# Graph layer and top-2 mixture-of-experts feed-forward on normalised tokens

A Trainium2 kernel in raw Bass, and a series of changes to it. Each change is traced through the code, then its result is given.

The kernel walks a software pipeline of steps, unrolled by eight. Each step with a token tile left normalises one 128-token tile, stores it as a hi/lo F16 record, forms router and graph products on PE, and writes the tile's initial output rows from `xin`. Every four tiles, dve picks the top two experts. Pool scatters the records into per-expert regions of `records`, and dve lists the 256-row tiles that are ready. About `LAG` steps behind, sp loads a listed row tile. PE, act and dve run its expert's two matrix products and Gelu, and pool gathers the old output rows and scatters the sums back. Counted semaphores order every hand-over between engines, and between dependent instructions on dve.

## The inputs

The reference program's inputs, by name, type and shape:

~~~text
x: float32 [128, 128, 256]
adj: float32 [128, 128]
L0_gnn_b: float32 [128]
L0_ffn_Wr: float32 [256, 8]
L0_ffn_br: float32 [8]
L0_ffn_W1: float32 [8, 256, 1024]
L0_ffn_b1: float32 [8, 1024]
L0_ffn_W2: float32 [8, 1024, 256]
L0_ffn_b2: float32 [8, 256]
~~~

## The kernel

This version passes the check below. Parts that the changes do not touch are left out, as marked.

~~~python
from contextlib import ExitStack
import numpy as np
import concourse.bass as bass
from concourse import mybir
F32, F16, I32, U16 = mybir.dt.float32, mybir.dt.float16, mybir.dt.int32, mybir.dt.uint16
ALU = mybir.AluOpType
ACT = mybir.ActivationFunctionType
AX = mybir.AxisListType
P = 128
GRAPHS, NODES, D, DFF, E, K = 128, 128, 256, 1024, 8, 2
TOKENS = GRAPHS * NODES
EPS = 1e-5
CAP = int(np.ceil(1.25 * TOKENS * K / E))
GROUP = 4
NG = GRAPHS // GROUP
SLOTS = 2 * P
NF = TOKENS * K // SLOTS + E - 1
DC, FC = D // P, DFF // P
RTILES = TOKENS // SLOTS + 1
REGION = RTILES * SLOTS
EMPTY_TILE = E * RTILES
ROW = 2 * D + 2 * E + 2
COL_W, COL_TOK = 2 * D, 2 * D + 2 * E
ENTRY_BITS = 7
DEFAULT = (E - 1) * 128 + EMPTY_TILE - (E - 1) * RTILES
XS, WS, HS = 2.0**11, 2.0**8, 2.0**6
LAG = 20
STEPS = NF + LAG + 3
UNROLL = 8
class Step:
    def __init__(self, i, u, reg=None, turns=1):
        self.i, self.u, self.reg = i, u, reg
        self.first = UNROLL * u + i
        self.last = self.first + UNROLL * (turns - 1)
    def at(self, off, limit):
        a, b = (0 <= t - off < limit for t in (self.first, self.last))
        assert a == b
        return a
    def later(self, off, n):
        a, b = (t - off >= n for t in (self.first, self.last))
        assert a == b
        return a
    def val(self, off=0, div=1, mult=1, plus=0):
        base = mult * ((self.first - off) // div) + plus
        return base if self.reg is None else self.reg * (UNROLL // div * mult) + base
    def slot(self, off, n):
        return (self.i - off) % n
def steps(eng, body):
    def run(u0, u1):
        for u in range(u0, u1):
            for i in range(UNROLL):
                if UNROLL * u + i < STEPS:
                    body(Step(i, u))
    def loop(u0, u1):
        with eng.Fori(0, u1 - u0) as reg:
            for i in range(UNROLL):
                body(Step(i, u0, reg, u1 - u0))
    full = (LAG + 3) // UNROLL + 1
    drain = GRAPHS // UNROLL
    run(0, full)
    loop(full, drain - 1)
    run(drain - 1, STEPS // UNROLL + 1)
def build(nc, x, adj, gnn_b, Wr, br, W1, b1, W2, b2, out):
    x_rows = x.rearrange("b p c -> (b p) c")
    out_rows = out.rearrange("b p c -> (b p) c")
    out_words = out_rows.bitcast(I32)
    records = nc.dram_tensor("records", [(EMPTY_TILE + 1) * SLOTS, ROW], U16, kind="Internal").ap()
    with ExitStack() as ctx:
        def sb(name, shape, dt):
            return ctx.enter_context(nc.sbuf_tensor(name, shape, dt))
        def sem(name):
            return ctx.enter_context(nc.semaphore(name))
        w_all = sb("w_all", [P, E, 4, DC * DFF], F16)
        b1_col = sb("b1_col", [P, E * FC], F32)
        b2_bc = sb("b2_bc", [P, E, D], F32)
        hidden = sb("hidden", [P, 2, 2, FC * SLOTS], F16)
        stage = hidden[:].bitcast(F32).rearrange("p a b c -> p a (b c)")
        h32 = sb("h32", [P, 2, 2 * SLOTS], F32)
        rows = sb("rows", [P, 2, 2, ROW], U16)
        xt = sb("xt", [P, 2, 2, 2 * SLOTS], F16)
        tok = sb("tok", [P, 4, 2], I32)
        wsel = sb("wsel", [P, 4, 2], F32)
        old = sb("old", [P, 2, 2, D], F32)
        res = sb("res", [P, 2, 2, D], F32)
        xin = sb("xin", [P, 8, D], F32)
        xs = sb("xs", [P, 2, D], F32)
        rec = sb("rec", [P, 8, ROW], U16)
        xta = sb("xta", [P, 2, 4 * P], F16)
        stats = sb("stats", [P, 4, 6], F32)
        mv = sb("mv", [P, 4, 2], F32)
        var_eps = sb("var_eps", [P, 2], F32)
        minus_half = sb("minus_half", [P, 1], F32)
        rstd = sb("rstd", [P, 4], F32)
        amax = sb("amax", [P, 3], F32)
        ident = sb("ident", [P, P], F16)
        identf = sb("identf", [P, P], F32)
        before = sb("before", [P, P], F16)
        beforef = sb("beforef", [E, E], F32)
        ones = sb("ones", [P, P], F16)
        onesf = sb("onesf", [E, E], F32)
        iota_i = sb("iota_i", [P, 1 + NF], I32)
        rank = sb("rank", [P, E], F32)
        region_row = sb("region_row", [P, E], F32)
        entry_no = sb("entry_no", [E, NF], F32)
        entry_base = sb("entry_base", [E, 1], F32)
        tok_no = sb("tok_no", [P, GROUP], F32)
        pad_rec = sb("pad_rec", [P, ROW], U16)
        adj_in = sb("adj_in", [P, P], F32)
        adj_t = sb("adj_t", [P, 2, P], F16)
        wr_in = sb("wr_in", [P, DC, E], F32)
        wr16 = sb("wr16", [P, DC, 2 * E], F16)
        br_bc = sb("br_bc", [P, E], F32)
        gb_col = sb("gb_col", [P, 1], F32)
        lg = sb("lg", [P, GROUP, 2 * E], F32)
        r = {n: sb("r_" + n, [P, GROUP, E], F32) for n in (
            "L", "eq", "rk", "oh1", "L2", "oh2", "D", "E", "W", "pos", "keep", "v1", "v2")}
# ... lines 117 to 130 left out
        ps1 = [ctx.enter_context(nc.psum_tensor(f"ps1_{k}", [P, 2 * SLOTS], F32)) for k in range(4)]
        psy = ctx.enter_context(nc.psum_tensor("psy", [P, 2, D], F32))
        ps_xt = ctx.enter_context(nc.psum_tensor("ps_xt", [P, 2, 2 * SLOTS], F16))
        psa = ctx.enter_context(nc.psum_tensor("psa", [P, 512], F32))
# ... lines 135 to 137 left out
        pss = ctx.enter_context(nc.psum_tensor("pss", [P, 512], F32))
# ... lines 139 to 197 left out
        def table(t, st, off, n=1):
            return t[0:1, bass.DynSlice(st.val(off), n)] if st.reg is not None else t[0:1, st.val(off):st.val(off) + n]
        def load_expert(eng, st, off):
            return eng.value_load(table(expert_t, st, off), min_val=0, max_val=E - 1)
        def wait_alone(eng, semaphore, value):
            eng.wait_ge(semaphore, value)
            eng.sem_inc(waits_alone[eng.engine], 1)
        def min_list(st, off):
            return NG - 1 if st.later(off, GROUP * (NG - 2)) else st.val(off, GROUP, 1, 1)
        @block.sync
        def _(sp):
            def x_load(st, off):
                pair = st.slot(off, 8) // 2
                src = x_rows.rearrange("(t p) c -> p t c", p=P)
                t0 = st.val(off)
                tiles = src[:, bass.DynSlice(t0, 2), :] if st.reg is not None else src[:, t0:t0 + 2, :]
                sp.dma_start(xin[:, 2 * pair:2 * pair + 2, :], tiles).then_inc(x_in[pair], 16)
            def w_load(k):
                if k >= 2:
                    sp.wait_ge(w_hi, k - 1)
                    sp.wait_ge(w_lo, k - 1)
                src = (W1, W2)[k % 2][k // 2].rearrange("(c p) f -> p c f", p=P)
                c = (DC, FC)[k % 2]
                sp.dma_start(stage[:, k % 2, :].rearrange("p (c f) -> p c f", c=c), src).then_inc(w_in[k % 2], 16)
# ... lines 222 to 227 left out
            sp.dma_start(h32[0:E * FC, 0, 0:P], b1.rearrange("e (c p) -> (e c) p", p=P)).then_inc(const_in, 16)
            sp.dma_start(b2_bc[:], b2.rearrange("(a e) d -> a e d", a=1).broadcast_to([P, E, D])).then_inc(const_in, 16)
            sp.wait_ge(pool_set, 4)
            for h in range(2):
                r0 = EMPTY_TILE * SLOTS + h * P
                sp.dma_start(records[r0:r0 + P, :], pad_rec[:]).then_inc(empty_out, 16)
            def body(st):
                if st.reg is None and st.first < 2 * E:
                    w_load(st.first)
                off = LAG - 2
                if st.at(off, NF):
                    if st.slot(off, 4) == 0:
                        m = (st.first - off) // GROUP
                        if st.later(off, GROUP * (NG - 2)):
                            if st.first - off == GROUP * (NG - 2):
                                sp.wait_ge(list_done, NG - 1)
                                sp.wait_ge(pads_out, 16 * 2 * E)
                                sp.wait_ge(empty_out, 32)
                        else:
                            sp.wait_ge(list_done, st.val(off, GROUP, 1, 1))
                            for k in range(GROUP):
                                sp.wait_ge(scattered[st.slot(off - 2 * GROUP, 8) + k],
                                           st.val(off - 2 * GROUP, 8, 32, 32))
                    if st.later(off, 2):
                        sp.wait_ge(xt_psum, st.val(off, plus=-1))
                        sp.wait_ge(meta_done, st.val(off, plus=-1))
                    q = sp.value_load(table(rowtile_t, st, off), min_val=0, max_val=EMPTY_TILE)
                    src = records.rearrange("(n h p) c -> n p h c", h=2, p=P)[bass.DynSlice(q, 1)]
                    slot = st.slot(off, 2)
                    sp.dma_start(rows[:, slot], src.rearrange("n p h c -> p (n h) c")).then_inc(rows_in[slot], 16)
                if st.i % 2 == 0 and st.at(-4, GRAPHS):
                    if st.later(4, 0):
                        for k in range(2):
                            sp.wait_ge(init_out[st.slot(4, 4) + k], st.val(4, 4, 16, 16))
                    x_load(st, -4)
                if st.at(1, GRAPHS):
                    sp.wait_ge(init_done, st.val(0))
                    src = xin[:, st.slot(1, 8), :]
                    dst = out_rows.rearrange("(t p) c -> t p c", p=P)
                    t0 = st.val(1)
                    dst = dst[bass.DynSlice(t0, 1)].rearrange("t p c -> (t p) c") if st.reg is not None else dst[t0]
                    sp.dma_start(dst, src).then_inc(init_out[st.slot(1, 4)], 16)
                if st.reg is None and st.first == GRAPHS + 2:
                    sp.wait_ge(counts_done, 1)
                    for e in range(E):
                        n = sp.value_load(count_t[0:1, e:e + 1], min_val=0, max_val=TOKENS)
                        for h in range(2):
                            dst = records[bass.DynSlice(n + (e * REGION + h * P), P), :]
                            sp.dma_start(dst, pad_rec[:]).then_inc(pads_out, 16)
            steps(sp, body)
            for k in range(2):
                sp.wait_ge(added[k], 32 * ((NF + 1 - k) // 2))
        @block.gpsimd
        def _(pool):
            pool.memset(ident[:], 0.0)
            pool.memset(identf[:], 0.0)
            pool.memset(before[:], 1.0)
            pool.memset(pad_rec[:], 0)
            pool.memset(minus_half[:], -0.5)
            pool.memset(beforef[:], 1.0)
            pool.memset(onesf[:], 1.0)
            pool.memset(ones[:], 1.0)
            pool.memset(old[:], 0.0).then_inc(pool_set, 1)
            pool.wait_ge(pool_set, 1)
            pool.affine_select(out=ident[:], in_=ident[:], compare_op=ALU.not_equal, fill=1.0, base=0,
                               pattern=[[-1, P]], channel_multiplier=1)
            pool.affine_select(out=identf[:], in_=identf[:], compare_op=ALU.not_equal, fill=1.0, base=0,
# ... lines 295 to 299 left out
            pool.iota(iota_i[:, 0:1], pattern=[[0, 1]], base=0, channel_multiplier=1)
            pool.iota(iota_i[:, 1:1 + NF], pattern=[[1, NF]], base=0, channel_multiplier=0).then_inc(pool_set, 1)
            pool.memset(pad_rec[:, COL_TOK:ROW].bitcast(I32), TOKENS).then_inc(pool_set, 1)
            def inverse_deviation(st, off):
                slot = st.slot(off, 4)
                wait_alone(pool, stats_done, st.val(off, plus=1))
                two = st.slot(off, 2)
                pool.tensor_scalar(var_eps[:, two:two + 1], mv[:, slot, 1:2], EPS, None, ALU.add).then_inc(var_done, 1)
                pool.wait_ge(var_done, st.val(off, plus=1))
                pool.tensor_tensor(rstd[:, slot:slot + 1], var_eps[:, two:two + 1], minus_half[:], ALU.pow).then_inc(rstd_done, 1)
            def records_out(st, off, par):
                slot = st.slot(off, 8)
                for k in range(K):
                    pool.indirect_dma_start(
                        out=records, out_offset=bass.IndirectOffsetOnAxis(
                            ap=dest[:, par, k, slot % GROUP:slot % GROUP + 1], axis=0),
                        in_=rec[:, slot, :], in_offset=None).then_inc(scattered[slot], 16)
            def body(st):
                off = LAG + 2
                if st.at(off, NF):
                    slot = st.slot(off, 2)
                    wait_alone(pool, res_done, st.val(off, plus=1))
                    for h in range(2):
                        pool.indirect_dma_start(
                            out=out_rows, out_offset=bass.IndirectOffsetOnAxis(
                                ap=tok[:, st.slot(off, 4), h:h + 1], axis=0),
                            in_=res[:, slot, h, :], in_offset=None,
                            bounds_check=TOKENS - 1, oob_is_err=False).then_inc(added[slot], 16)
                if st.i % 4 >= 2:
                    first = st.i % 4 * 2 - 4
                    goff = GROUP + st.i % 4 - first
                    if st.at(goff, GRAPHS):
                        if first == 0:
                            wait_alone(pool, routed, st.val(goff, GROUP, 1, 1))
                        records_out(st, goff, st.slot(goff, 8) // GROUP)
                        records_out(st, goff - 1, st.slot(goff, 8) // GROUP)
                off = LAG + 1
                if st.at(off, NF):
                    slot = st.slot(off, 2)
                    wait_alone(pool, meta_done, st.val(off, plus=1))
                    if st.later(off, 1):
                        wait_alone(pool, added[1 - slot], st.val(off + 1, 2, 32, 32))
                    if st.slot(off, 4) == 0 and not st.later(off, GROUP * (NG - 2)):
                        for k in range(4):
                            wait_alone(pool, init_out[k], st.val(off - 2 * GROUP, GROUP, 16, 16))
                    for h in range(2):
                        pool.indirect_dma_start(
                            out=old[:, slot, h, :].bitcast(I32), out_offset=None, in_=out_words,
                            in_offset=bass.IndirectOffsetOnAxis(ap=tok[:, st.slot(off, 4), h:h + 1], axis=0),
                            bounds_check=TOKENS - 1, oob_is_err=False).then_inc(old_in[slot], 16)
                if st.at(-3, GRAPHS):
                    inverse_deviation(st, -3)
            for t in range(3):
                inverse_deviation(Step(t, 0), 0)
            steps(pool, body)
        @block.scalar
        def _(act):
            act.wait_ge(pe_set, 1)
            act.activation(adj_t[:, 0, :], ps1[0][:, 0:P], ACT.Copy, scale=WS)
            act.activation(b1_col[:], ps1[1][:, 0:E * FC], ACT.Copy).then_inc(act_set, 1)
            def body(st):
                if st.reg is None and st.first < 2 * E:
                    k = st.first
                    act.wait_ge(w_in[k % 2], 16 * (k // 2 + 1))
                    act.activation(w_all[:, k // 2, 2 * (k % 2), :], stage[:, k % 2, :], ACT.Copy,
                                   scale=WS).then_inc(w_hi, 1)
                off = LAG
                if st.at(off, NF):
                    e = load_expert(act, st, off)
                    for c in range(FC):
                        if c % 2 == 0:
                            act.wait_ge(h_psum, st.val(off, 1, FC, c + 2))
                        if c % 2 == 0 and (st.later(off, 1) or c >= 4):
                            act.wait_ge(h_done, st.val(off, 1, FC // 2, c // 2 - 1))
                        act.activation(h32[:, c // 2 % 2, c % 2 * SLOTS:(c % 2 + 1) * SLOTS],
                                       ps1[c // 2][:, c % 2 * SLOTS:(c % 2 + 1) * SLOTS], ACT.Gelu,
                                       bias=b1_col[:, bass.DynSlice(e * FC + c, 1)],
                                       scale=1 / (XS * WS)).then_inc(gelu_done, 1)
                off = LAG - 1
                if st.at(off, NF):
                    act.wait_ge(xt_psum, st.val(off, plus=1))
                    if st.later(off, 2):
                        act.wait_ge(h_psum, st.val(off, 1, FC, -FC))
                    act.activation(xt[:, st.slot(off, 2)], ps_xt[:], ACT.Copy).then_inc(xt_done, 1)
                if st.at(0, GRAPHS):
                    act.wait_ge(xta_psum, st.val(0, plus=1))
                    if st.later(0, 2):
                        act.wait_ge(gnn_done, st.val(0, plus=-1))
                    act.activation(xta[:, st.slot(0, 2), :], ps_xta, ACT.Copy).then_inc(xta_done, 1)
                if st.i % GROUP == 0 and st.at(GROUP, GRAPHS):
                    act.wait_ge(diff_done, st.val(GROUP, GROUP, 1, 1))
                    if st.later(GROUP, GROUP):
                        act.wait_ge(routed, st.val(GROUP, GROUP))
                    act.activation(r["E"][:], r["D"][:], ACT.Exp).then_inc(exp_done, 1)
            steps(act, body)
        @block.vector
        def _(dve):
            links = [0]
            def link(ins):
                links[0] += 1
                ins.then_inc(dve_set, 1)
                dve.wait_ge(dve_set, links[0])
            def do_stats(st, off):
                pair = st.slot(off, 8) // 2
                dve.wait_ge(x_in[pair], st.val(off, 8, 16, 16))
                dve.bn_stats(stats[:, st.slot(off, 4), :], xin[:, st.slot(off, 8), :]).then_inc(stats_mid, 1)
                wait_alone(dve, stats_mid, st.val(off, plus=1))
                dve.bn_aggr(mv[:, st.slot(off, 4), :], stats[:, st.slot(off, 4), :]).then_inc(stats_done, 1)
            def do_xs(st, off):
                slot = st.slot(off, 4)
                dve.wait_ge(rstd_done, st.val(off, plus=1))
                dve.tensor_scalar(xs[:, st.slot(off, 2), :], xin[:, st.slot(off, 8), :], mv[:, slot, 0:1], rstd[:, slot:slot + 1],
                                  ALU.subtract, ALU.mult).then_inc(xs_done, 1)
            def do_rec_hi(st, off):
                slot = st.slot(off, 8)
                if st.later(off, 8):
                    dve.wait_ge(scattered[slot], st.val(off, 8, 32))
                dve.wait_ge(xs_done, st.val(off, plus=1))
                dve.tensor_scalar(rec[:, slot, 0:D].bitcast(F16), xs[:, st.slot(off, 2), :], XS, None, ALU.mult).then_inc(rec_hi, 1)
            def do_rec_lo(st, off):
                slot = st.slot(off, 8)
                dve.wait_ge(rec_hi, st.val(off, plus=1))
                dve.scalar_tensor_tensor(rec[:, slot, D:2 * D].bitcast(F16), xs[:, st.slot(off, 2), :], XS, rec[:, slot, 0:D].bitcast(F16),
                                         ALU.mult, ALU.subtract).then_inc(rec_done, 1)
            for t in range(3):
                do_stats(Step(t, 0), 0)
            dve.wait_ge(pool_set, 4)
            dve.memset(count[:], 0.0)
            dve.memset(chosen[:], 0.0)
            dve.memset(entries[:], 0.0)
            dve.memset(ev[:], 0.0)
            dve.tensor_scalar(rank[:], iota_i[:, 1:1 + E], -1.0, float(E), ALU.mult, ALU.add)
# ... lines 432 to 437 left out
            dve.scalar_tensor_tensor(wr16[:, :, E:2 * E], wr_in[:], WS, wr16[:, :, 0:E], ALU.mult, ALU.subtract)
            dve.tensor_copy(s["a"][:, 0:1], iota_i[:, 0:1])
            dve.wait_ge(act_set, 1)
            link(dve.scalar_tensor_tensor(adj_t[:, 1, :], ps1[0][:, 0:P], WS, adj_t[:, 0, :], ALU.mult, ALU.subtract))
            link(dve.tensor_scalar(tok_no[:], tok_no[:], s["a"][:, 0:1], None, ALU.add))
            setup_links = links[0]
            do_xs(Step(0, 0), 0)
            do_rec_hi(Step(0, 0), 0)
            do_rec_lo(Step(0, 0), 0)
            TOP, REST, FULL, NEW = 13, 17, 5, 6
            PER_GROUP = TOP + REST + FULL + NEW
            class Chain:
                def __init__(self, st, off, start):
                    self.st, self.off, self.start, self.k = st, off, start, 0
                def __call__(self, ins):
                    self.k += 1
                    ins.then_inc(chain, 1)
                    dve.wait_ge(chain, self.st.val(self.off, GROUP, PER_GROUP, self.start + self.k))
            def bc(a):
                return a[:, :, None].broadcast_to([P, GROUP, E])
            def over_tiles(a):
                return a[:, None, :].broadcast_to([P, GROUP, E])
            def top(link, values, m, rk, onehot):
                link(dve.tensor_reduce(s[m][:], values[:], AX.X, ALU.max))
                link(dve.tensor_tensor(r["eq"][:], values[:], bc(s[m]), ALU.is_equal))
                link(dve.tensor_tensor(r["rk"][:], r["eq"][:], over_tiles(rank), ALU.mult))
                link(dve.tensor_reduce(s[rk][:], r["rk"][:], AX.X, ALU.max))
                link(dve.tensor_tensor(onehot[:], r["rk"][:], bc(s[rk]), ALU.is_equal))
            def route_top(st, off):
# ... lines 467 to 469 left out
                link(dve.tensor_tensor(r["L"][:], r["L"][:], over_tiles(br_bc), ALU.add))
                top(link, r["L"], "m1", "r1", r["oh1"])
                dve.tensor_tensor(r["D"][:], r["L"][:], bc(s["m1"]), ALU.subtract).then_inc(diff_done, 1)
                link(dve.scalar_tensor_tensor(r["L2"][:], r["oh1"][:], -1e30, r["L"][:], ALU.mult, ALU.add))
                top(link, r["L2"], "m2", "r2", r["oh2"])
                if st.later(off, GROUP):
                    dve.wait_ge(pos_done, st.val(off, GROUP))
                dve.tensor_tensor(chosen[:, 0:GROUP, :], r["oh1"][:], r["oh2"][:], ALU.add).then_inc(chosen_done, 1)
                dve.wait_ge(chosen_done, st.val(off, GROUP, 1, 1))
                assert link.k == TOP
            def route_rest(st, off):
                link = Chain(st, off, TOP)
                par = st.slot(off, 8) // GROUP
                recs = rec[:, GROUP * par:GROUP * par + GROUP, :]
                dve.wait_ge(exp_done, st.val(off, GROUP, 1, 1))
                link(dve.tensor_reduce(s["a"][:], r["E"][:], AX.X, ALU.add))
                link(dve.reciprocal(s["b"][:], s["a"][:]))
                link(dve.tensor_tensor(r["W"][:], r["E"][:], bc(s["b"]), ALU.mult))
                link(dve.tensor_tensor(r["W"][:], r["W"][:], chosen[:, 0:GROUP, :], ALU.mult))
                link(dve.tensor_reduce(s["a"][:], r["W"][:], AX.X, ALU.add))
                link(dve.tensor_scalar(s["a"][:], s["a"][:], 1e-9, None, ALU.add))
                link(dve.reciprocal(s["b"][:], s["a"][:]))
                link(dve.tensor_tensor(r["W"][:], r["W"][:], bc(s["b"]), ALU.mult))
                dve.wait_ge(pos_done, st.val(off, GROUP, 1, 1))
                link(dve.tensor_tensor(r["pos"][:], ps_pos[:, 0:GROUP, :], over_tiles(count), ALU.add))
                dve.tensor_tensor(count[:], count[:], ps_pos[:, GROUP, :], ALU.add).then_inc(pos_read, 1)
                link(dve.tensor_scalar(r["keep"][:], r["pos"][:], float(CAP), None, ALU.is_lt))
                link(dve.tensor_tensor(r["W"][:], r["W"][:], r["keep"][:], ALU.mult))
                link(dve.tensor_reduce(s["a"][:], r["W"][:], AX.X, ALU.add))
                link(dve.tensor_scalar(s["a"][:], s["a"][:], 1e-9, None, ALU.add))
                link(dve.reciprocal(s["b"][:], s["a"][:]))
                link(dve.tensor_tensor(r["pos"][:], r["pos"][:], over_tiles(region_row), ALU.add))
                dve.tensor_tensor(recs[:, :, COL_W:COL_TOK].bitcast(F32), r["W"][:], bc(s["b"]), ALU.mult)
                dve.tensor_copy(recs[:, :, COL_TOK:ROW].bitcast(I32), tok_no[:][:, :, None])
                dve.tensor_tensor(r["v1"][:], r["oh1"][:], r["pos"][:], ALU.mult)
                link(dve.tensor_tensor(r["v2"][:], r["oh2"][:], r["pos"][:], ALU.mult))
                dve.tensor_scalar(tok_no[:], tok_no[:], float(GROUP * P), None, ALU.add)
                dve.tensor_reduce(s["c"][:], r["v1"][:], AX.X, ALU.add)
                link(dve.tensor_reduce(s["d"][:], r["v2"][:], AX.X, ALU.add))
                dve.tensor_copy(dest[:, par, 0, :], s["c"][:])
                dve.tensor_copy(dest[:, par, 1, :], s["d"][:]).then_inc(routed, 1)
                dve.wait_ge(routed, st.val(off, GROUP, 1, 1))
                assert link.k == REST
            def full_tiles(link, up):
                link(dve.tensor_tensor(ev_cc[:], count[0:E, :], identf[0:E, 0:E], ALU.mult))
                link(dve.tensor_reduce(ev[:, 5:6], ev_cc[:], AX.X, ALU.add))
                link(dve.tensor_scalar(ev_i[:, 0:1], ev[:, 5:6], float(up), None, ALU.add))
                link(dve.tensor_scalar(ev_i[:, 1:2], ev_i[:, 0:1], 8, None, ALU.logical_shift_right))
                link(dve.tensor_copy(ev[:, 1:2], ev_i[:, 1:2]))
                dve.tensor_tensor(ev[:, 2:3], ev[:, 1:2], ev[:, 0:1], ALU.subtract).then_inc(new_tiles, 1)
            def list_new(link):
                link(dve.tensor_copy(ev[:, 3:4], ps_first))
                link(dve.tensor_tensor(ev[:, 4:5], ev[:, 3:4], ev[:, 2:3], ALU.add))
                link(dve.scalar_tensor_tensor(ev[:, 5:6], ev[:, 0:1], entry_base[:, 0:1], ev[:, 3:4],
                                              ALU.add, ALU.subtract))
                dve.tensor_copy(ev[:, 0:1], ev[:, 1:2])
                link(dve.tensor_scalar(ev_a[:], entry_no[:], ev[:, 3:4], None, ALU.is_ge))
                link(dve.scalar_tensor_tensor(ev_b[:], entry_no[:], ev[:, 4:5], ev_a[:], ALU.is_lt, ALU.mult))
                link(dve.scalar_tensor_tensor(ev_a[:], entry_no[:], ev[:, 5:6], ev_b[:], ALU.add, ALU.mult))
                dve.tensor_tensor(entries[:], entries[:], ev_a[:], ALU.add).then_inc(entries_done, 1)
            def tables(link, window, n):
                def win(t):
                    return t[0:1, window]
                link(dve.tensor_scalar(win(entry_t), ps_list[:, window], float(DEFAULT), None, ALU.add))
                link(dve.tensor_scalar(win(expert_t), win(entry_t), ENTRY_BITS, None, ALU.logical_shift_right))
                dve.scalar_tensor_tensor(win(rowtile_t), win(expert_t), float(RTILES - 128), win(entry_t),
                                         ALU.mult, ALU.add).then_inc(list_done, 1)
            def routing(st):
                part = st.i % GROUP
                if part == 0 and st.at(2 * GROUP, GRAPHS) and st.later(2 * GROUP, 2 * GROUP):
                    dve.wait_ge(list_psum, st.val(2 * GROUP, GROUP, 1, 1))
                    first = st.val(4 * GROUP, GROUP, GROUP)
                    tab = Tables(st)
                    tables(tab, bass.DynSlice(first, GROUP) if st.reg is not None else slice(first, first + GROUP), GROUP)
                if part == 0 and st.at(GROUP, GRAPHS):
                    route_top(st, GROUP)
                if part == 1 and st.at(GROUP + 1, GRAPHS):
                    route_rest(st, GROUP + 1)
                if part == 2 and st.at(GROUP + 2, GRAPHS):
                    if st.later(GROUP + 2, GROUP):
                        dve.wait_ge(entries_done, st.val(GROUP + 2, GROUP))
                    full_tiles(Chain(st, GROUP + 2, TOP + REST), 0)
                if part == 3 and st.at(GROUP + 3, GRAPHS):
                    dve.wait_ge(first_done, st.val(GROUP + 3, GROUP, 1, 1))
                    if st.later(GROUP + 3, GROUP):
                        dve.wait_ge(list_psum, st.val(GROUP + 3, GROUP))
                    list_new(Chain(st, GROUP + 3, TOP + REST + FULL))
                if st.reg is None:
                    fin = lambda ins: (ins.then_inc(dve_set, 1), last.__setitem__(0, last[0] + 1),
                                       dve.wait_ge(dve_set, last[0]))
                    if st.first == GRAPHS + GROUP - 2:
                        dve.tensor_copy(count_t[:], count[0:1, :]).then_inc(counts_done, 1)
                    if st.first == GRAPHS + GROUP + 1:
                        dve.wait_ge(entries_done, NG)
                        full_tiles(fin, SLOTS - 1)
                    if st.first == GRAPHS + GROUP + 2:
                        dve.wait_ge(first_done, NG + 1)
                        dve.wait_ge(list_psum, NG)
                        list_new(fin)
                    if st.first == GRAPHS + GROUP + 3:
                        dve.wait_ge(list_psum, NG + 1)
                        tables(fin, slice(GROUP * (NG - 2), NF), NF - GROUP * (NG - 2))
            last = [setup_links]
            class Tables:
                def __init__(self, st):
                    self.st, self.k = st, 0
                def __call__(self, ins):
                    self.k += 1
                    ins.then_inc(tab_sem, 1)
                    dve.wait_ge(tab_sem, self.st.val(4 * GROUP, GROUP, 2, self.k))
            def body(st):
# ... lines 581 to 585 left out
                if yt:
                    slot = st.slot(off, 2)
                    e = load_expert(dve, st, off)
                    if st.later(off, 2):
                        dve.wait_ge(added[slot], st.val(off, 2, 32))
                    dve.wait_ge(y_psum, st.val(off, plus=1))
                    dve.scalar_tensor_tensor(res[:, slot], psy[:], 1 / (HS * WS),
# ... lines 593 to 596 left out
                if yt:
                    dve.wait_ge(old_in[slot], st.val(off, 2, 32, 32))
                    dve.wait_ge(y_read, st.val(off, plus=1))
                    for h in range(2):
                        ins = dve.scalar_tensor_tensor(res[:, slot, h], res[:, slot, h],
                                                       wsel[:, st.slot(off, 4), h:h + 1], old[:, slot, h],
                                                       ALU.mult, ALU.add)
                    ins.then_inc(res_done, 1)
                if nxt:
                    do_rec_lo(st, -1)
# ... lines 607 to 618 left out
                    def hi(q):
                        dve.wait_ge(gelu_done, st.val(off, 1, FC, 2 * q + 2))
                        if q == 0 and st.later(off, 2):
                            dve.wait_ge(y_psum, st.val(off, plus=-1))
                        if q == 0 and not st.later(off, 2):
                            dve.wait_ge(w_hi, 2 * E)
                        dve.tensor_scalar(hidden[:, par, 0, q * 2 * SLOTS:(q + 1) * 2 * SLOTS], h32[:, q % 2, :],
                                          HS, None, ALU.mult).then_inc(h_hi, 1)
                    def lo(q):
                        dve.wait_ge(h_hi, st.val(off, 1, FC // 2, q + 1))
                        cols = slice(q * 2 * SLOTS, (q + 1) * 2 * SLOTS)
                        dve.scalar_tensor_tensor(hidden[:, par, 1, cols], h32[:, q % 2, :], HS,
                                                 hidden[:, par, 0, cols], ALU.mult, ALU.subtract).then_inc(h_done, 1)
# ... lines 632 to 640 left out
                if st.at(off, NF):
                    slot = st.slot(off, 2)
                    if st.slot(off, 4) == 0:
                        wait_alone(dve, list_done, min_list(st, off))
                    e = load_expert(dve, st, off)
                    dve.wait_ge(rows_in[slot], st.val(off, 2, 16, 16))
# ... lines 647 to 667 left out
        def _(pe):
            pe.wait_ge(const_in, 16 * 6)
            pe.wait_ge(pool_set, 2)
            pe.transpose(ps1[0][:, 0:P], adj_in[:], identf[:])
            pe.transpose(ps1[1][:, 0:E * FC], h32[0:E * FC, 0, 0:P], identf[0:E * FC, 0:E * FC]).then_inc(pe_set, 1)
            pe.wait_ge(dve_set, 2)
            def products(psum, parts):
                for n, (a, b) in enumerate(parts):
                    ins = pe.matmul(psum, a, b, start=n == 0, stop=n == len(parts) - 1)
                return ins
            def routing(st):
                part = st.i % GROUP
                if part == 0 and st.at(2 * GROUP, GRAPHS):
                    wait_alone(pe, entries_done, st.val(2 * GROUP, GROUP, 1, 1))
                    if st.later(2 * GROUP, 3 * GROUP):
                        wait_alone(pe, list_done, st.val(2 * GROUP, GROUP, 1, -2))
                    whole_list()
                if part == 1 and st.at(GROUP + 1, GRAPHS):
                    pe.wait_ge(chosen_done, st.val(GROUP + 1, GROUP, 1, 1))
                    if st.later(GROUP + 1, GROUP):
                        pe.wait_ge(pos_read, st.val(GROUP + 1, GROUP))
                    pe.matmul(ps_pos, before[:], chosen[:], start=True, stop=False)
                    for k in range(GROUP):
                        ins = pe.matmul(ps_pos[:, k + 1:, :], ones[:],
                                        chosen[:, k:k + 1, :].broadcast_to([P, GROUP - k, E]),
                                        start=False, stop=k == GROUP - 1)
                    ins.then_inc(pos_done, 1)
                if part == 3 and st.at(GROUP + 3, GRAPHS):
                    wait_alone(pe, new_tiles, st.val(GROUP + 3, GROUP, 1, 1))
                    first_entries()
                if st.reg is None and st.first == GRAPHS + GROUP + 2:
                    pe.wait_ge(new_tiles, NG + 1)
                    first_entries()
                if st.reg is None and st.first == GRAPHS + GROUP + 3:
                    pe.wait_ge(entries_done, NG + 1)
                    pe.wait_ge(list_done, NG - 2)
                    whole_list()
            def first_entries():
                pe.matmul(ps_first, beforef[:], ev[:, 2:3], start=True, stop=False)
                pe.matmul(ps_first, onesf[:], ev[:, 0:1], start=False, stop=True).then_inc(first_done, 1)
            def whole_list():
                pe.matmul(ps_list, ones[0:E, 0:1], entries[:], start=True, stop=True).then_inc(list_psum, 1)
            def body(st):
                routing(st)
                off = LAG
                if st.at(off, NF):
                    slot = st.slot(off, 2)
                    if st.slot(off, 4) == 0:
                        pe.wait_ge(list_done, min_list(st, off))
                    if st.reg is None and st.first == off:
                        pe.wait_ge(w_hi, 2 * E)
                        pe.wait_ge(w_lo, 2 * E)
                    e = load_expert(pe, st, off)
                    pe.wait_ge(xt_done, st.val(off, plus=1))
                    for c in range(FC):
# ... lines 723 to 725 left out
                        for dc in range(DC):
# ... lines 727 to 729 left out
                            parts += [(wh, xh), (wh, xl), (wl, xh)]
                        products(ps1[c // 2][:, c % 2 * SLOTS:(c % 2 + 1) * SLOTS], parts).then_inc(h_psum, 1)
                off = LAG - 1
                if st.at(off, NF):
# ... lines 734 to 737 left out
                    for h in range(2):
                        for c in range(4):
                            ins = pe.transpose(ps_xt[:, c // 2, (c % 2 * 2 + h) * P:(c % 2 * 2 + h + 1) * P],
                                               rows[:, slot, h, c * P:(c + 1) * P].bitcast(F16), ident[:])
                    ins.then_inc(xt_psum, 1)
                if st.at(0, GRAPHS):
                    pe.wait_ge(rec_done, st.val(0, plus=1))
                    if st.later(0, 1):
                        pe.wait_ge(amax_done, st.val(0))
                    for c in range(4):
                        ins = pe.transpose(ps_xta[:, c * P:(c + 1) * P], rec[:, st.slot(0, 8), c * P:(c + 1) * P].bitcast(F16),
                                           ident[:])
                    ins.then_inc(xta_psum, 1)
                def token_products():
                    if st.at(0, GRAPHS):
                        pe.wait_ge(xta_done, st.val(0, plus=1))
                        slot = st.slot(0, 8)
                        products(ps_lg,
                                 [(xta[:, st.slot(0, 2), c * P:(c + 1) * P], wr16[:, c % 2, :]) for c in range(4)])
                        hi, lo = (rec[:, slot, k * D:(k + 1) * D].bitcast(F16) for k in range(2))
                        products(ps_gnn, [(adj_t[:, 0], hi), (adj_t[:, 0], lo), (adj_t[:, 1], hi)]).then_inc(gnn_done, 1)
                off = LAG + 1
                if st.at(off, NF):
                    slot = st.slot(off, 2)
                    e = load_expert(pe, st, off)
                    if st.later(off, 1):
                        pe.wait_ge(y_read, st.val(off))
                    for c in range(FC):
                        if c == FC // 2:
                            token_products()
                        if c % 2 == 0:
# ... lines 769 to 771 left out
                        for n, (k, w) in enumerate(((0, wh), (1, wh), (0, wl))):
                            for h in range(2):
                                ins = pe.matmul(psy[:, h, :],
                                                hidden[:, slot, k, c * SLOTS + h * P:c * SLOTS + (h + 1) * P], w,
                                                start=c == 0 and n == 0 and h == 0, stop=c == FC - 1 and n == 2 and h == 1)
                    ins.then_inc(y_psum, 1)
                else:
                    token_products()
            w_cols = w_all[:].rearrange("p e k c -> p (e k c)")
            steps(pe, body)
_INS = ["x", "adj", "L0_gnn_b", "L0_ffn_Wr", "L0_ffn_br", "L0_ffn_W1", "L0_ffn_b1", "L0_ffn_W2", "L0_ffn_b2"]
def kernel(**inputs):
# ... lines 784 to 787 left out
    for name in _INS:
        a = np.ascontiguousarray(inputs[name])
        arrays[f"in_{name}"] = a
        args.append(nc.dram_tensor(f"in_{name}", a.shape, mybir.dt.from_np(a.dtype), kind="ExternalInput").ap())
    out = nc.dram_tensor("out", (GRAPHS, NODES, D), F32, kind="ExternalOutput").ap()
# ... lines 793 to 796 left out
~~~

## The check

Each version is built for the chip and then run in the instruction-level simulator with its race detector on. The run must end, and the outputs must be finite and agree with the reference within bounds. A version can fail by a data race (a PSUM bank conflict among them), a semaphore race, a deadlock, NaN or inf, wrong values, a read of memory that it has not written, or a refusal by the build. The simulator fills memory that was never written with NaN and refuses most reads of bytes that still belong to an earlier tile.

## Change 1, to the kernel above

~~~diff
--- before.py
+++ after.py
@@ -344,7 +344,7 @@
                             wait_alone(pool, init_out[k], st.val(off - 2 * GROUP, GROUP, 16, 16))
                     for h in range(2):
                         pool.indirect_dma_start(
-                            out=old[:, slot, h, :].bitcast(I32), out_offset=None, in_=out_words,
+                            out=old[:, slot, h, :], out_offset=None, in_=out_rows,
                             in_offset=bass.IndirectOffsetOnAxis(ap=tok[:, st.slot(off, 4), h:h + 1], axis=0),
                             bounds_check=TOKENS - 1, oob_is_err=False).then_inc(old_in[slot], 16)
                 if st.at(-3, GRAPHS):
~~~

The change gathers the old output rows as F32 from out_rows into old, where it gathered them as I32 words from out_words. Two things are to be checked: whether in_=out_rows and out=old[:, slot, h, :] agree in dtype and row length so that each tok index copies the same bytes, and whether every row gathered has been written under the waits on init_out and added.

`out` is declared F32 and `out_rows` views it as rows of D = 256 elements; `old` is `[P, 2, 2, D]` in F32. Both sides of the gather are F32 rows of 1024 bytes, so nothing is cast, and each `tok` index steps by the same 1024 bytes as with I32 words. `bounds_check=TOKENS - 1` still counts rows: a padding token 16384 is skipped and leaves what `old` held, first set by `pool.memset(old[:], 0.0)`.

In `tables`, step s reads the list of group (s - 8) / 4 and fills the window from s - 16. Tiles 4m to 4m + 3 therefore come from groups 0 to m + 2, that is token tiles up to 4m + 11. At tile 4m pool waits for 16 * (m + 3) on each of four `init_out[k]`, which is the count that token tiles 0 to 4m + 11 add; the change leaves these waits as they were. At m = 29 this is 512, all 128 tiles.

The wait on `added[1 - slot]` holds tile t's gather until tile t - 1's scatter has landed, so each gathered row is written and current.

Verdict: it passes the check.

Result: the version passed the check.

## Change 2, to the kernel above

This one passes the check and is taken as given; a later change starts from it.

~~~diff
--- before.py
+++ after.py
@@ -675,40 +675,7 @@
                 for n, (a, b) in enumerate(parts):
                     ins = pe.matmul(psum, a, b, start=n == 0, stop=n == len(parts) - 1)
                 return ins
-            def routing(st):
-                part = st.i % GROUP
-                if part == 0 and st.at(2 * GROUP, GRAPHS):
-                    wait_alone(pe, entries_done, st.val(2 * GROUP, GROUP, 1, 1))
-                    if st.later(2 * GROUP, 3 * GROUP):
-                        wait_alone(pe, list_done, st.val(2 * GROUP, GROUP, 1, -2))
-                    whole_list()
-                if part == 1 and st.at(GROUP + 1, GRAPHS):
-                    pe.wait_ge(chosen_done, st.val(GROUP + 1, GROUP, 1, 1))
-                    if st.later(GROUP + 1, GROUP):
-                        pe.wait_ge(pos_read, st.val(GROUP + 1, GROUP))
-                    pe.matmul(ps_pos, before[:], chosen[:], start=True, stop=False)
-                    for k in range(GROUP):
-                        ins = pe.matmul(ps_pos[:, k + 1:, :], ones[:],
-                                        chosen[:, k:k + 1, :].broadcast_to([P, GROUP - k, E]),
-                                        start=False, stop=k == GROUP - 1)
-                    ins.then_inc(pos_done, 1)
-                if part == 3 and st.at(GROUP + 3, GRAPHS):
-                    wait_alone(pe, new_tiles, st.val(GROUP + 3, GROUP, 1, 1))
-                    first_entries()
-                if st.reg is None and st.first == GRAPHS + GROUP + 2:
-                    pe.wait_ge(new_tiles, NG + 1)
-                    first_entries()
-                if st.reg is None and st.first == GRAPHS + GROUP + 3:
-                    pe.wait_ge(entries_done, NG + 1)
-                    pe.wait_ge(list_done, NG - 2)
-                    whole_list()
-            def first_entries():
-                pe.matmul(ps_first, beforef[:], ev[:, 2:3], start=True, stop=False)
-                pe.matmul(ps_first, onesf[:], ev[:, 0:1], start=False, stop=True).then_inc(first_done, 1)
-            def whole_list():
-                pe.matmul(ps_list, ones[0:E, 0:1], entries[:], start=True, stop=True).then_inc(list_psum, 1)
             def body(st):
-                routing(st)
                 off = LAG
                 if st.at(off, NF):
                     slot = st.slot(off, 2)
@@ -756,6 +723,36 @@
                                  [(xta[:, st.slot(0, 2), c * P:(c + 1) * P], wr16[:, c % 2, :]) for c in range(4)])
                         hi, lo = (rec[:, slot, k * D:(k + 1) * D].bitcast(F16) for k in range(2))
                         products(ps_gnn, [(adj_t[:, 0], hi), (adj_t[:, 0], lo), (adj_t[:, 1], hi)]).then_inc(gnn_done, 1)
+                    if st.i % GROUP == 0 and st.at(GROUP, GRAPHS):
+                        pe.wait_ge(chosen_done, st.val(GROUP, GROUP, 1, 1))
+                        if st.later(GROUP, GROUP):
+                            pe.wait_ge(pos_read, st.val(GROUP, GROUP))
+                        pe.matmul(ps_pos, before[:], chosen[:], start=True, stop=False)
+                        for k in range(GROUP):
+                            ins = pe.matmul(ps_pos[:, k + 1:, :], ones[:],
+                                            chosen[:, k:k + 1, :].broadcast_to([P, GROUP - k, E]),
+                                            start=False, stop=k == GROUP - 1)
+                        ins.then_inc(pos_done, 1)
+                    def first_entries():
+                        pe.matmul(ps_first, beforef[:], ev[:, 2:3], start=True, stop=False)
+                        pe.matmul(ps_first, onesf[:], ev[:, 0:1], start=False, stop=True).then_inc(first_done, 1)
+                    def whole_list():
+                        pe.matmul(ps_list, ones[0:E, 0:1], entries[:], start=True, stop=True).then_inc(list_psum, 1)
+                    if st.i % GROUP == 2 and st.at(GROUP + 2, GRAPHS):
+                        wait_alone(pe, new_tiles, st.val(GROUP + 2, GROUP, 1, 1))
+                        first_entries()
+                    if st.i % GROUP == 3 and st.at(GROUP + 3, GRAPHS):
+                        wait_alone(pe, entries_done, st.val(GROUP + 3, GROUP, 1, 1))
+                        if st.later(GROUP + 3, 3 * GROUP):
+                            wait_alone(pe, list_done, st.val(GROUP + 3, GROUP, 1, -2))
+                        whole_list()
+                    if st.reg is None and st.first == GRAPHS + GROUP + 1:
+                        pe.wait_ge(new_tiles, NG + 1)
+                        first_entries()
+                    if st.reg is None and st.first == GRAPHS + GROUP + 2:
+                        pe.wait_ge(entries_done, NG + 1)
+                        pe.wait_ge(list_done, NG - 2)
+                        whole_list()
                 off = LAG + 1
                 if st.at(off, NF):
                     slot = st.slot(off, 2)
~~~

## Change 3, on top of change 2

~~~diff
--- before.py
+++ after.py
@@ -14,7 +14,7 @@
 GROUP = 4
 NG = GRAPHS // GROUP
 SLOTS = 2 * P
-NF = TOKENS * K // SLOTS + E - 1
+NF = TOKENS * K // SLOTS + E
 DC, FC = D // P, DFF // P
 RTILES = TOKENS // SLOTS + 1
 REGION = RTILES * SLOTS
@@ -276,7 +276,7 @@
                             sp.dma_start(dst, pad_rec[:]).then_inc(pads_out, 16)
             steps(sp, body)
             for k in range(2):
-                sp.wait_ge(added[k], 32 * ((NF + 1 - k) // 2))
+                sp.wait_ge(added[k], 32 * (NF // 2))
         @block.gpsimd
         def _(pool):
             pool.memset(ident[:], 0.0)
~~~

The change raises NF by one tile to TOKENS * K // SLOTS + E and makes both closing waits on added 32 * (NF // 2). Two things are to be checked: whether the added tile gets a valid expert and row tile from entries, DEFAULT and tables at every step that handles it, and whether the closing waits equal the scatters counted on added[0] and added[1].

Every token has two one-hot choices, so the eight counts sum to 32768. The closing `full_tiles(fin, SLOTS - 1)` rounds each up to tiles of 256, at most (32768 + 8 * 255) / 256, below 136. The `is_lt` mask in `list_new` thus fills columns 0 to 134 only, and column 135 keeps the 0.0 of `dve.memset(entries[:], 0.0)`.

The last `tables` call takes `slice(GROUP * (NG - 2), NF)`, now 120 to 135. It turns 0 + 961 into expert 961 >> 7 = 7 and row tile 961 - 7 * 63 = 520, which is `EMPTY_TILE`, the last of 521 in `records`. sp waits for `list_done` 31 and `empty_out` 32 before tile 120, ahead of tile 135. STEPS becomes 159, and tile 135's scatter falls at step 157.

Tiles 0 to 135 put 68 on each parity. Each tile issues two scatters of 16; the Trainium skill's "DMA: Bandwidth & Descriptors" states that all 16 engines post on SWDGE whatever the shape. Both semaphores end at 2176, which is `32 * (NF // 2)`.

Verdict: it passes the check.

Result: the version passed the check.

## Change 4, on top of change 3

~~~diff
--- before.py
+++ after.py
@@ -2,7 +2,7 @@
 import numpy as np
 import concourse.bass as bass
 from concourse import mybir
-F32, F16, I32, U16 = mybir.dt.float32, mybir.dt.float16, mybir.dt.int32, mybir.dt.uint16
+F32, F16, I32 = mybir.dt.float32, mybir.dt.float16, mybir.dt.int32
 ALU = mybir.AluOpType
 ACT = mybir.ActivationFunctionType
 AX = mybir.AxisListType
@@ -63,8 +63,7 @@
 def build(nc, x, adj, gnn_b, Wr, br, W1, b1, W2, b2, out):
     x_rows = x.rearrange("b p c -> (b p) c")
     out_rows = out.rearrange("b p c -> (b p) c")
-    out_words = out_rows.bitcast(I32)
-    records = nc.dram_tensor("records", [(EMPTY_TILE + 1) * SLOTS, ROW], U16, kind="Internal").ap()
+    records = nc.dram_tensor("records", [(EMPTY_TILE + 1) * SLOTS, ROW], F16, kind="Internal").ap()
     with ExitStack() as ctx:
         def sb(name, shape, dt):
             return ctx.enter_context(nc.sbuf_tensor(name, shape, dt))
@@ -76,7 +75,7 @@
         hidden = sb("hidden", [P, 2, 2, FC * SLOTS], F16)
         stage = hidden[:].bitcast(F32).rearrange("p a b c -> p a (b c)")
         h32 = sb("h32", [P, 2, 2 * SLOTS], F32)
-        rows = sb("rows", [P, 2, 2, ROW], U16)
+        rows = sb("rows", [P, 2, 2, ROW], F16)
         xt = sb("xt", [P, 2, 2, 2 * SLOTS], F16)
         tok = sb("tok", [P, 4, 2], I32)
         wsel = sb("wsel", [P, 4, 2], F32)
@@ -84,7 +83,7 @@
         res = sb("res", [P, 2, 2, D], F32)
         xin = sb("xin", [P, 8, D], F32)
         xs = sb("xs", [P, 2, D], F32)
-        rec = sb("rec", [P, 8, ROW], U16)
+        rec = sb("rec", [P, 8, ROW], F16)
         xta = sb("xta", [P, 2, 4 * P], F16)
         stats = sb("stats", [P, 4, 6], F32)
         mv = sb("mv", [P, 4, 2], F32)
@@ -104,7 +103,7 @@
         entry_no = sb("entry_no", [E, NF], F32)
         entry_base = sb("entry_base", [E, 1], F32)
         tok_no = sb("tok_no", [P, GROUP], F32)
-        pad_rec = sb("pad_rec", [P, ROW], U16)
+        pad_rec = sb("pad_rec", [P, ROW], F16)
         adj_in = sb("adj_in", [P, P], F32)
         adj_t = sb("adj_t", [P, 2, P], F16)
         wr_in = sb("wr_in", [P, DC, E], F32)
@@ -282,7 +281,7 @@
             pool.memset(ident[:], 0.0)
             pool.memset(identf[:], 0.0)
             pool.memset(before[:], 1.0)
-            pool.memset(pad_rec[:], 0)
+            pool.memset(pad_rec[:], 0.0)
             pool.memset(minus_half[:], -0.5)
             pool.memset(beforef[:], 1.0)
             pool.memset(onesf[:], 1.0)
@@ -344,7 +343,7 @@
                             wait_alone(pool, init_out[k], st.val(off - 2 * GROUP, GROUP, 16, 16))
                     for h in range(2):
                         pool.indirect_dma_start(
-                            out=old[:, slot, h, :].bitcast(I32), out_offset=None, in_=out_words,
+                            out=old[:, slot, h, :], out_offset=None, in_=out_rows,
                             in_offset=bass.IndirectOffsetOnAxis(ap=tok[:, st.slot(off, 4), h:h + 1], axis=0),
                             bounds_check=TOKENS - 1, oob_is_err=False).then_inc(old_in[slot], 16)
                 if st.at(-3, GRAPHS):
@@ -415,11 +414,11 @@
                 if st.later(off, 8):
                     dve.wait_ge(scattered[slot], st.val(off, 8, 32))
                 dve.wait_ge(xs_done, st.val(off, plus=1))
-                dve.tensor_scalar(rec[:, slot, 0:D].bitcast(F16), xs[:, st.slot(off, 2), :], XS, None, ALU.mult).then_inc(rec_hi, 1)
+                dve.tensor_scalar(rec[:, slot, 0:D], xs[:, st.slot(off, 2), :], XS, None, ALU.mult).then_inc(rec_hi, 1)
             def do_rec_lo(st, off):
                 slot = st.slot(off, 8)
                 dve.wait_ge(rec_hi, st.val(off, plus=1))
-                dve.scalar_tensor_tensor(rec[:, slot, D:2 * D].bitcast(F16), xs[:, st.slot(off, 2), :], XS, rec[:, slot, 0:D].bitcast(F16),
+                dve.scalar_tensor_tensor(rec[:, slot, D:2 * D], xs[:, st.slot(off, 2), :], XS, rec[:, slot, 0:D],
                                          ALU.mult, ALU.subtract).then_inc(rec_done, 1)
             for t in range(3):
                 do_stats(Step(t, 0), 0)
@@ -444,8 +443,8 @@
             do_xs(Step(0, 0), 0)
             do_rec_hi(Step(0, 0), 0)
             do_rec_lo(Step(0, 0), 0)
-            TOP, REST, FULL, NEW = 13, 17, 5, 6
-            PER_GROUP = TOP + REST + FULL + NEW
+            R1, R2 = 14, 22
+            PER_GROUP = R1 + R2 + 12
             class Chain:
                 def __init__(self, st, off, start):
                     self.st, self.off, self.start, self.k = st, off, start, 0
@@ -476,9 +475,11 @@
                     dve.wait_ge(pos_done, st.val(off, GROUP))
                 dve.tensor_tensor(chosen[:, 0:GROUP, :], r["oh1"][:], r["oh2"][:], ALU.add).then_inc(chosen_done, 1)
                 dve.wait_ge(chosen_done, st.val(off, GROUP, 1, 1))
-                assert link.k == TOP
+                assert link.k <= R1
+                for _ in range(R1 - link.k):
+                    link(dve.memset(s["d"][:, 0:1], 0.0))
             def route_rest(st, off):
-                link = Chain(st, off, TOP)
+                link = Chain(st, off, R1)
                 par = st.slot(off, 8) // GROUP
                 recs = rec[:, GROUP * par:GROUP * par + GROUP, :]
                 dve.wait_ge(exp_done, st.val(off, GROUP, 1, 1))
@@ -509,7 +510,9 @@
                 dve.tensor_copy(dest[:, par, 0, :], s["c"][:])
                 dve.tensor_copy(dest[:, par, 1, :], s["d"][:]).then_inc(routed, 1)
                 dve.wait_ge(routed, st.val(off, GROUP, 1, 1))
-                assert link.k == REST
+                assert link.k <= R2
+                for _ in range(R2 - link.k):
+                    link(dve.memset(s["d"][:, 0:1], 0.0))
             def full_tiles(link, up):
                 link(dve.tensor_tensor(ev_cc[:], count[0:E, :], identf[0:E, 0:E], ALU.mult))
                 link(dve.tensor_reduce(ev[:, 5:6], ev_cc[:], AX.X, ALU.add))
@@ -548,12 +551,12 @@
                 if part == 2 and st.at(GROUP + 2, GRAPHS):
                     if st.later(GROUP + 2, GROUP):
                         dve.wait_ge(entries_done, st.val(GROUP + 2, GROUP))
-                    full_tiles(Chain(st, GROUP + 2, TOP + REST), 0)
+                    full_tiles(Chain(st, GROUP + 2, R1 + R2), 0)
                 if part == 3 and st.at(GROUP + 3, GRAPHS):
                     dve.wait_ge(first_done, st.val(GROUP + 3, GROUP, 1, 1))
                     if st.later(GROUP + 3, GROUP):
                         dve.wait_ge(list_psum, st.val(GROUP + 3, GROUP))
-                    list_new(Chain(st, GROUP + 3, TOP + REST + FULL))
+                    list_new(Chain(st, GROUP + 3, R1 + R2 + 5))
                 if st.reg is None:
                     fin = lambda ins: (ins.then_inc(dve_set, 1), last.__setitem__(0, last[0] + 1),
                                        dve.wait_ge(dve_set, last[0]))
~~~

The change stores records as F16 instead of U16, gathers old as F32, and pads the routing chain with memsets to new fixed counts. Two things are to be checked: whether the increments of chain in each group add up to the PER_GROUP that the next group's waits assume, and whether F16 rec, rows, records and pad_rec keep the bits of the COL_W and COL_TOK fields.

After padding, a group raises `chain` 14 times in `route_top` and 22 in `route_rest`; `full_tiles` has 5 links and `list_new` 6. That makes 47, while `PER_GROUP` is 48. Group 0's waits run from 1 to 47 and fit. Group 1's first link, at step 8, raises `chain` to 48 and waits for 49, which dve alone could supply: a deadlock, but a later one.

Columns COL_W to COL_TOK of `rec` hold F32 weights, two F16 columns each. A weight's high half is at most 0x3F80, finite as F16. Its low half is free mantissa bits, and 2046 of 65536 patterns are F16 NaN. One tile has 128 * 2 non-zero weights, about eight NaNs.

Pool's scatter reads `in_=rec[:, slot, :]` as F16 from step 6, once `routed` is 1. At step 7 dve's record for tile 8 needs `scattered[0]` at 32, so this read precedes step 8. A chip's same-dtype copy would keep the bits, so the NaN breaks only the simulator's rule; the `chain` count would hang the chip too.

Verdict: it produces NaN or inf.

Result: the version produced NaN or inf.

~~~text
NonfiniteError: rec has 7 nan elements, 0.010318396226415096%
~~~
